# A change to a kernel

A Trainium2 kernel in raw Bass. Each change is traced through the code before it is run; then its result is given, and at the end why.

## The inputs

The reference program's inputs, by name, type and shape:

~~~text
L0_attn_a_x: float32 [16, 512, 256]
L0_attn_a_in_proj_w: float32 [256, 1024]
L0_attn_a_in_proj_b: float32 [1024]
L0_attn_a_conv_w: float32 [512, 1, 4]
L0_attn_a_conv_b: float32 [512]
L0_attn_a_x_proj_w: float32 [512, 544]
L0_attn_a_x_proj_b: float32 [544]
L0_attn_a_dt_proj_w: float32 [16, 512]
L0_attn_a_dt_proj_b: float32 [512]
L0_attn_a_D: float32 [512]
L0_attn_a_out_proj_w: float32 [512, 256]
L0_attn_a_out_proj_b: float32 [256]
L0_attn_b_w_q: float32 [256, 256]
L0_attn_b_w_k: float32 [256, 256]
L0_attn_b_w_v: float32 [256, 256]
L0_ffn_Wr: float32 [256, 8]
L0_ffn_W1: float32 [8, 256, 1024]
L0_ffn_b1: float32 [8, 1024]
L0_ffn_W2: float32 [8, 1024, 256]
L0_ffn_b2: float32 [8, 256]
~~~

## The kernel

This version passes the check below. Parts that the changes do not touch are left out, as marked.

~~~python
from contextlib import ExitStack
import numpy as np
import concourse.bass as bass
from concourse import mybir
ACT = mybir.ActivationFunctionType
ALU = mybir.AluOpType
AX = mybir.AxisListType
F32 = mybir.dt.float32
BF16 = mybir.dt.bfloat16
F32R = mybir.dt.float32r
U32 = mybir.dt.uint32
P = 128
B, T, C = 16, 512, 256
NT, NC = T // P, C // P
DI, NS, DC = 512, 16, 4
ND = DI // P
E, H, K = 8, 1024, 2
NH = H // P
CAP = int(T / E * 1.25)
HALF = B // 2
ROWS = HALF * CAP
NR = ROWS // P
SLOTS = 2 * E * ROWS
EPS = 1e-5
FAR = float(2 * SLOTS)
RESET = 1.0e4
GN = 4
NG = NS // GN
# ... lines 29 to 35 stand in the diff
        self.sem, self.per, self.ahead = sem, per, ahead
    def grant(self, eng):
        eng.sem_inc(self.sem, self.per * self.ahead)
    def at(self, row, n):
        value = (row + self.ahead) * self.per + n
        return max(value, 0) if isinstance(value, int) else value
# ... lines 42 to 48 left out
        self.norm = Norm(sb, sem, k, "r_norm")
# ... lines 50 to 60 left out
        self.steps = Count(sem("r_steps"), ROUTE_STEPS)
# ... lines 62 to 73 left out
        self.steps = Count(sem(name + "_steps"), NT + 6)
        self.rstd_ready = Count(sem(name + "_rstd_ready"), 1)
        self.ready = Count(sem(name + "_ready"), NT)
def norm_stats(dve, n, x, row):
    done = n.steps
    for j in range(NT):
        dve.bn_stats(n.stats[:, j, :], x[:, j, :]).then_inc(done.sem, 1)
    me, m2e, mo, m2o = (n.stats[:, :, i] for i in (1, 2, 4, 5))
    total, diff, sq, mean, var = (n.ln[:, i, :] for i in range(5))
    dve.wait_ge(done.sem, done.at(row, NT))
    dve.tensor_tensor(total, me, mo, ALU.add).then_inc(done.sem, 1)
    dve.tensor_tensor(diff, me, mo, ALU.subtract).then_inc(done.sem, 1)
    dve.scalar_tensor_tensor(sq, m2e, C * EPS, m2o, ALU.add, ALU.add).then_inc(done.sem, 1)
    dve.wait_ge(done.sem, done.at(row, NT + 3))
    dve.tensor_scalar(mean, total, 0.5, None, ALU.mult).then_inc(done.sem, 1)
    dve.scalar_tensor_tensor(diff, diff, 0.25, diff, ALU.mult, ALU.mult).then_inc(done.sem, 1)
    dve.wait_ge(done.sem, done.at(row, NT + 5))
    dve.scalar_tensor_tensor(var, sq, 1.0 / C, diff, ALU.mult, ALU.add).then_inc(done.sem, 1)
def norm_rstd(pool, n, row):
    pool.wait_ge(n.steps.sem, n.steps.at(row, NT + 6))
    pool.tensor_tensor(n.ln[:, 5, :], n.ln[:, 4, :], n.k.minus_half[:], ALU.pow).then_inc(n.rstd_ready.sem, 1)
# ... lines 95 to 187 left out
        r.k.slots, bass.IndirectOffsetOnAxis(ap=r.send[:, n:n + 1], axis=0), r.xn[:, n // K, :], None,
# ... lines 189 to 193 left out
def build_kit(nc, ctx, w):
    k = Kit()
    def sb(name, shape, dt=F32):
        return ctx.enter_context(nc.sbuf_tensor(name, shape, dt))
    def sem(name):
        return ctx.enter_context(nc.semaphore(name))
    k.ident, k.identb = sb("ident", [P, P]), sb("identb", [P, P], BF16)
    k.earlier, k.ones = sb("earlier", [P, P], BF16), sb("ones", [P, P], BF16)
    k.future = sb("future", [P, T], BF16)
    k.iota_e, k.row_base = sb("iota_e", [P, E]), sb("row_base", [P, B])
    k.minus_half = sb("minus_half", [P, NT])
# ... lines 205 to 226 stand in the diff
            pool.affine_select(out=k.earlier[:], in_=k.earlier[:], compare_op=ALU.is_ge, fill=1.0, base=0,
                               pattern=[[-1, P]], channel_multiplier=1).then_inc(shaped, 1)
            pool.affine_select(out=k.future[:, T - P:], in_=k.future[:, T - P:], compare_op=ALU.is_ge, fill=-1.0e30, base=0,
                               pattern=[[-1, P]], channel_multiplier=1).then_inc(shaped, 1)
            pool.iota(k.iota_e[:], [[1, E]], base=0, channel_multiplier=0,
                      allow_small_or_imprecise_dtypes=True).then_inc(shaped, 1)
            pool.iota(k.row_base[:], [[E * ROWS, 2], [CAP, HALF]], base=0, channel_multiplier=0,
                      allow_small_or_imprecise_dtypes=True).then_inc(shaped, 1)
            pool.wait_ge(shaped, 6)
        @block.sync
        def _(sp):
# ... lines 238 to 250 stand in the diff
        def sb(name, shape, dt=F32):
            return ctx.enter_context(nc.sbuf_tensor(name, shape, dt))
        def sem(name):
            return ctx.enter_context(nc.semaphore(name))
# ... lines 255 to 257 left out
        b_db, w_conv, b_conv = sb("b_db", [48, 1]), sb("w_conv", [P, ND, DC]), sb("b_conv", [P, ND])
        d_skip, b_out = sb("d_skip", [P, ND]), sb("b_out", [P, C])
        xt, xnT = sb("xt", [P, NT, C]), sb("xnT", [P, NC, T])
        norm = Norm(sb, sem, k, "norm")
        xc = sb("xc", [P, ND, DC - 1 + T])
        hx, th = sb("hx", [P, ND, T]), sb("th", [P, 2, T])
# ... lines 264 to 267 left out
        da, dbu, hs = (sb(n, [P, DEEP, SN, T]) for n in ("da", "dbu", "hs"))
        x1 = sb("x1", [P, NT, C])
        ys = ctx.enter_context(nc.psum_tensor("ys", [P, ND, T], F32))
        ring = ctx.enter_context(nc.psum_tensor("ring", [P, 2, T], F32))
        ob = ctx.enter_context(nc.psum_tensor("ob", [P, 2, T], F32))
# ... lines 273 to 279 stand in the diff
        x1_based = Count(sem("x1_based"), 1)
        TJ, IJ, SJ = 0, NC, NC + ND
        DJ = SJ + 2
        UJ = [SJ + 1] + [DJ + ND + m for m in range(ND - 1)]
        ZJ = UJ[-1] + 1
        JOBS = ZJ + ND
# ... lines 286 to 292 stand in the diff
        da_ready, dbu_ready = Count(sem("da_ready"), STEPS), Count(sem("dbu_ready"), STEPS)
        scanned, summed = Count(sem("scanned"), STEPS), Count(sem("summed"), STEPS)
        added = Count(sem("added"), len(ADDED))
# ... lines 296 to 298 left out
        def load_consts(sp):
# ... lines 300 to 312 left out
            sp.dma_start(w_dt[NS:NS + 1, :], w["dt_proj_b"].rearrange("(a n) -> a n", a=1)).then_inc(loaded, 16)
            sp.wait_ge(bias_one, 2)
            sp.dma_start(b_db[0:NS, :], w["x_proj_b"][0:NS].rearrange("(n a) -> n a", a=1)).then_inc(loaded, 16)
            sp.dma_start(b_db[32:48, :], w["x_proj_b"][NS:2 * NS].rearrange("(n a) -> n a", a=1)).then_inc(loaded, 16)
        def load_x(sp, row):
            sp.wait_ge(job_mm.sem, job_mm.at(row - 1, TJ + NC))
            sp.dma_start(xt[:], w["x"][row].rearrange("(j p) c -> p j c", p=P)).then_inc(x_ld.sem, 16)
        def load_x1(sp, row):
            sp.wait_ge(r.norm.ready.sem, r.norm.ready.at(row - 1, NT))
            sp.wait_ge(x1_st.sem, x1_st.at(row - 1, 16))
            sp.dma_start(x1[:], w["x"][row].rearrange("(j p) c -> p j c", p=P)).then_inc(x1_ld.sem, 16)
# ... lines 324 to 329 stand in the diff
        def spread_b(sp, row, par, g):
            if g == 0:
                sp.wait_ge(b_st.sem, b_st.at(row, 16))
                sp.sem_inc(sp_held, 1)
            sp.wait_ge(dbu_ready.sem, dbu_ready.at(row, (g - 1) * STEPS // NG))
            src = k.b_rows[par, g * GN:(g + 1) * GN, :].rearrange("n t -> (n t)").partition_broadcast(P)
            sp.dma_start(bb[:, g % 2].rearrange("p n t -> p (n t)"), src).then_inc(bb_ld[g].sem, 16)
# ... lines 337 to 342 left out
        def input_step(pool, row, par, s):
# ... lines 344 to 349 left out
            pool.tensor_tensor(dbu[:, s % DEEP], du[:, par, dt, :].unsqueeze(1).to_broadcast([P, SN, T]),
                               bb[:, g % 2, part * SN:(part + 1) * SN, :], ALU.mult).then_inc(dbu_ready.sem, 1)
        def turned(act, row, par, c):
            act.wait_ge(job_mm.sem, job_mm.at(row, TJ + c + 1))
            act.activation(xnT[:, c, :], ring[:, (par + TJ + c) % 2, :], ACT.Copy).then_inc(job_ev.sem, 1)
        def conv_input(act, row, par, m):
            act.wait_ge(job_mm.sem, job_mm.at(row, IJ + m + 1))
# ... lines 357 to 364 stand in the diff
                act.wait_ge(xc_ready.sem, xc_ready.at(row, m - 1))
            act.activation(th[:, m % 2, :], hx[:, m, :], ACT.Tanh).then_inc(thx_ready.sem, 1)
        def gate_input(act, row, par, m):
            act.wait_ge(job_mm.sem, job_mm.at(row, ZJ + m + 1))
            act.wait_ge(o_mm.sem, o_mm.at(row - 2, 2))
            act.activation(sz[:, par, m, :], ring[:, (par + ZJ + m) % 2, :], ACT.Identity, bias=b_z[:, m:m + 1],
                           scale=0.5).then_inc(job_ev.sem, 1)
        def tanh_z(act, row, par, m):
            act.wait_ge(job_ev.sem, job_ev.at(row, ZJ + m + 1))
# ... lines 374 to 382 left out
        def u_bias(act, row, par, m):
            act.wait_ge(job_mm.sem, job_mm.at(row, UJ[m] + 1))
            act.wait_ge(ys_read.sem, ys_read.at(row - 2, ND))
            act.activation(u[:, par, m, :], ring[:, (par + UJ[m]) % 2, :], ACT.Identity,
                           bias=b_u[:, m:m + 1]).then_inc(job_ev.sem, 1)
# ... lines 388 to 394 left out
        def log_part(act, row):
            act.wait_ge(exp_done.sem, exp_done.at(row, 1))
            act.activation(tail_of_xc, tail_of_xc, ACT.Ln, bias=1.0).then_inc(log_done.sem, 1)
        def decay_step(act, row, par, s):
# ... lines 399 to 402 left out
            for i in range(SN):
                ins = act.activation(da[:, s % DEEP, i, :], delta[:, par, dt, :], ACT.Exp,
# ... lines 405 to 416 stand in the diff
            dve.wait_ge(thx_ready.sem, thx_ready.at(row, m + 1))
            dve.scalar_tensor_tensor(hx[:, m, :], th[:, m % 2, :], 1.0, hx[:, m, :], ALU.add,
                                     ALU.mult).then_inc(xc_ready.sem, 1)
        def silu_z(dve, row, par, m):
            dve.wait_ge(thz_ready.sem, thz_ready.at(row, m + 1))
            dve.scalar_tensor_tensor(sz[:, par, m, :], th[:, m % 2, :], 1.0, sz[:, par, m, :], ALU.add,
                                     ALU.mult).then_inc(sz_ready.sem, 1)
# ... lines 424 to 522 left out
        def is_row(row, n):
            return isinstance(row, int) and row == n
        def last(row):
            return is_row(row, B - 1)
        def first(row):
            return is_row(row, 0)
        with nc.Block() as block:
            @block.sync
            def _(sp):
# ... lines 532 to 536 left out
                def one_row(row, par):
# ... lines 538 to 541 left out
                    if not first(row):
                        store_x1(sp, row - 1)
                    load_x1(sp, row)
                    spread_b(sp, row, par, 3)
# ... lines 546 to 551 stand in the diff
            @block.gpsimd
            def _(pool):
                pool.memset(w_dt[:], 0.0).then_inc(dt_cleared, 1)
                pool.memset(b_db[:], 0.0).then_inc(bias_one, 1)
                pool.wait_ge(bias_one, 1)
                pool.affine_select(out=b_db[:], in_=b_db[:], compare_op=ALU.not_equal, fill=1.0, base=-NS,
                                   pattern=[[0, 1]], channel_multiplier=1).then_inc(bias_one, 1)
                pool.memset(w_x[:, :, DI + NS:DI + 32], 0.0).then_inc(cleared, 1)
                pool.memset(xc[:, :, 0:DC - 1], 0.0).then_inc(cleared, 1)
                pool.wait_ge(loaded, 16 * CONSTS)
                norm_rstd(pool, norm, 0)
                def one_row(row, par):
                    for s in range(STEPS):
                        input_step(pool, row, par, s)
                        if s == 4 and not last(row):
                            norm_rstd(pool, norm, row + 1)
                        if s == 20 and not first(row):
# ... lines 569 to 574 stand in the diff
                for n in range(NT * K):
                    route_send(pool, r, B - 2, n)
                norm_rstd(pool, r.norm, B - 1)
# ... lines 578 to 581 left out
            def _(act):
                act.wait_ge(loaded, 16 * CONSTS)
                act.wait_ge(halved, 3)
                def first_part(row, par, s):
                    if s == 8:
                        for c in range(NC):
                            turned(act, row, par, c)
# ... lines 589 to 594 stand in the diff
                        delta_b(act, row, par)
# ... lines 596 to 608 left out
                def one_row(row, par):
                    for s in range(STEPS):
# ... lines 611 to 617 left out
                        if not last(row):
                            first_part(row + 1, 1 - par, s)
                        if not first(row):
# ... lines 621 to 627 stand in the diff
                    route_turned(act, r, B - 1, c)
                route_exp(act, r, B - 1)
            @block.vector
            def _(dve):
                dve.wait_ge(loaded, 16 * CONSTS)
                dve.wait_ge(cleared, 2)
                dve.tensor_scalar(b_z[:], b_in[:, ND:], 0.5, None, ALU.mult).then_inc(halved, 1)
                dve.tensor_scalar(w_conv[:], w_conv[:], 0.5, None, ALU.mult).then_inc(halved, 1)
                dve.tensor_scalar(b_conv[:], b_conv[:], 0.5, None, ALU.mult).then_inc(halved, 1)
                dve.wait_ge(halved, 3)
                def first_part(row, par, s):
                    if s == 0:
                        dve.wait_ge(x_ld.sem, x_ld.at(row, 16))
                        norm_stats(dve, norm, xt, row)
                    if s == 3:
                        norm_apply(dve, norm, xt, xt, row)
                    for m in range(ND):
                        if s == (8, 10, 12, 13)[m]:
# ... lines 646 to 654 stand in the diff
                def one_row(row, par):
                    for s in range(STEPS):
                        scan_step(dve, row, s)
                        if s - 1 in ADDED:
# ... lines 659 to 664 left out
                        if not first(row):
# ... lines 666 to 669 left out
                            if s == 16:
# ... lines 671 to 679 stand in the diff
                        if s in (28, 30):
# ... lines 681 to 691 left out
            def _(pe):
# ... lines 693 to 712 left out
                def one_row(row, par):
                    for s in range(STEPS):
# ... lines 715 to 717 left out
                        if not first(row):
# ... lines 719 to 721 left out
                            if s == 21:
                                for c in range(NC):
# ... lines 724 to 730 stand in the diff
                rows(pe, one_row)
# ... lines 732 to 737 left out
class Mixer:
    def __init__(self, sb, sem, name, k, copies, ahead, first=0):
        self.k, self.copies, self.first = k, copies, first
# ... lines 741 to 745 left out
        self.steps = Count(sem(name + "_steps"), 1 + NT * K, ahead)
def mix_fetch(pool, x, row, nth, copy):
    turn = row - x.first
# ... lines 749 to 758 left out
    done, turn = x.steps, row - x.first
# ... lines 760 to 768 left out
def experts_phase(nc, k, w, name, out=None):
    with ExitStack() as ctx:
        def sb(n, shape, dt=F32):
            return ctx.enter_context(nc.sbuf_tensor(f"{name}_{n}", shape, dt))
        def sem(n):
            return ctx.enter_context(nc.semaphore(f"{name}_{n}"))
        TURNS = 2 * E
        HN = 2
        HW = ROWS // HN
# ... lines 778 to 784 stand in the diff
        rows = sb("rows", [P, 2, NR, C])
        rowsT_hi, rowsT_lo = (sb(n, [P, NC, ROWS], F32R) for n in ("rowsT_hi", "rowsT_lo"))
        h = sb("h", [P, HB, ROWS])
        hT_hi, hT_lo = (sb(n, [P, NH, ROWS], F32R) for n in ("hT_hi", "hT_lo"))
# ... lines 789 to 792 left out
        if out is not None:
# ... lines 794 to 826 stand in the diff
        def weight_low(pool, turn, par, piece):
# ... lines 828 to 836 stand in the diff
                        mm = pe.transpose(tbank[:, job, r * P:(r + 1) * P], rows[:, par, r, job * P:(job + 1) * P],
                                          k.ident[:])
                else:
                    pe.wait_ge(t_lo.sem, t_lo.at(turn, 1))
                    for c in range(NC):
                        mm = pe.transpose(tbank[:, 0, c * P:(c + 1) * P], rows[:, par, 4, c * P:(c + 1) * P], k.ident[:])
                mm.then_inc(t_mm.sem, 1)
        def turned_part(t, job):
# ... lines 845 to 857 stand in the diff
                dve.tensor_tensor(low, bank, high.bitcast(F32), ALU.subtract).then_inc(t_lo.sem, 1)
        def first_product(pe, turn, par):
            for m in range(NH):
                for n in range(HN):
# ... lines 862 to 868 stand in the diff
                        pe.matmul(hbank[:, job % 4, 0:HW], w1_hi[:, par, c, ws], rowsT_hi[:, c, rs], start=(c == 0), stop=False)
                        pe.matmul(hbank[:, job % 4, 0:HW], w1_hi[:, par, c, ws], rowsT_lo[:, c, rs], start=False, stop=False)
                        mm = pe.matmul(hbank[:, job % 4, 0:HW], w1_lo[:, par, c, ws], rowsT_hi[:, c, rs], start=False,
                                       stop=(c == NC - 1))
                    mm.then_inc(h_mm.sem, 1)
        def relu(act, turn, par, m):
            for n in range(HN):
# ... lines 876 to 878 left out
                act.activation(h[:, m % HB, n * HW:(n + 1) * HW], hbank[:, job % 4, 0:HW], ACT.Relu,
                               bias=b1[:, par, m:m + 1]).then_inc(h_ev.sem, 1)
        def split_hidden(dve, turn, m):
            dve.wait_ge(h_ev.sem, h_ev.at(turn, (m + 1) * HN))
            dve.tensor_copy(hT_hi[:, m, :], h[:, m % HB, :]).then_inc(h_hi.sem, 1)
# ... lines 884 to 891 stand in the diff
                        pe.wait_ge(h_lo.sem, h_lo.at(turn, m + 1))
                    bank, rs = ybank[:, (par + r) % 2, 0:C], slice(r * P, (r + 1) * P)
                    pe.matmul(bank, hT_hi[:, m, rs], w2_hi[:, par, m, :], start=(m == 0), stop=False)
# ... lines 895 to 924 stand in the diff
                one_turn(2 * pair + 1, pair + 1, 1, None)
            with eng.Fori(E // 2, E - 1) as pair:
                one_turn(2 * pair, pair, 0, 2 * pair - E)
                one_turn(2 * pair + 1, pair + 1, 1, 2 * pair + 1 - E)
            one_turn(TURNS - 2, E - 1, 0, HALF - 2)
            one_turn(TURNS - 1, E, 1, HALF - 1)
        def last(turn):
            return isinstance(turn, int) and turn == TURNS - 1
        def mixes(row):
            return out is not None and row is not None
# ... lines 935 to 964 stand in the diff
                    act.wait_ge(b1_ready.sem, b1_ready.at(turn, 1))
# ... lines 966 to 972 stand in the diff
            @block.vector
            def _(dve):
                t_lo.grant(dve)
                h_lo.grant(dve)
                y_ev.grant(dve)
                if out is not None:
                    mixer.steps.grant(dve)
                turned_low(dve, 0)
                def one_turn(turn, next_pair, par, row):
# ... lines 982 to 989 stand in the diff
            @block.gpsimd
# ... lines 991 to 1009 stand in the diff
    with ExitStack() as ctx:
        def sb(name, shape, dt=F32):
            return ctx.enter_context(nc.sbuf_tensor("a_" + name, shape, dt))
        def sem(name):
            return ctx.enter_context(nc.semaphore("a_" + name))
        GAMMA = 1.0 / float(np.sqrt(np.float32(C)))
        wq, wk, wv = (sb(n, [P, NC, C]) for n in ("wq", "wk", "wv"))
        xa, x2 = sb("xa", [P, NT, C]), sb("x2", [P, 2, NT, C])
        xn, xnT = sb("xn", [P, NT, C]), sb("xnT", [P, NC, T])
        qT, kT, v = sb("qT", [P, NC, T]), sb("kT", [P, NC, T]), sb("v", [P, NT, C])
        top, bias = sb("top", [P, NT]), sb("bias", [P, NT])
# ... lines 1021 to 1028 left out
        mixer = Mixer(sb, sem, "mix", k, 1, 0)
        norm = Norm(sb, sem, k, "norm")
        loaded = sem("loaded")
# ... lines 1032 to 1038 left out
        def load_x(sp, row):
            sp.wait_ge(mixer.steps.sem, mixer.steps.at(row - 1, 1 + NT * K))
            sp.dma_start(xa[:], k.x1[row].rearrange("(j p) c -> p j c", p=P)).then_inc(x_ld.sem, 16)
# ... lines 1042 to 1047 left out
        def row_max(dve, row, i):
            dve.wait_ge(s_mm.sem, s_mm.at(row, i + 1))
            dve.tensor_reduce(top[:, i:i + 1], sbank[:, i % 2, 0:(i + 1) * P], AX.X, ALU.max).then_inc(max_ready.sem, 1)
            dve.wait_ge(max_ready.sem, max_ready.at(row, 2 * i + 1))
            dve.tensor_scalar(bias[:, i:i + 1], top[:, i:i + 1], -GAMMA, None, ALU.mult).then_inc(max_ready.sem, 1)
# ... lines 1053 to 1067 left out
        def qkv_copy(act, row, job):
            act.wait_ge(qkv_mm.sem, qkv_mm.at(row, job + 1))
            dst = (qT[:, job, :] if job < NC else kT[:, job - NC, :] if job < 2 * NC
# ... lines 1071 to 1075 left out
        def probs(act, row, i):
# ... lines 1077 to 1082 left out
            act.activation(pr[:, i % 2, 0:(i + 1) * P], sbank[:, i % 2, 0:(i + 1) * P], ACT.Exp, bias=bias[:, i:i + 1],
                           scale=GAMMA, accum_out=total[:, i:i + 1]).then_inc(exp_ready.sem, 1)
# ... lines 1085 to 1156 left out
        def is_row(row, n):
            return isinstance(row, int) and row == n
        with nc.Block() as block:
            @block.sync
            def _(sp):
                load_x(sp, 0)
                for t, n in ((wq, "w_q"), (wk, "w_k"), (wv, "w_v")):
                    sp.dma_start(t[:], w[n].rearrange("(k p) n -> p k n", p=P)).then_inc(loaded, 16)
# ... lines 1165 to 1172 left out
            def _(pool):
# ... lines 1174 to 1189 stand in the diff
                pool.wait_ge(r.sent.sem, r.sent.at(B - 1, 16 * NT * K))
# ... lines 1191 to 1219 left out
            def _(dve):
                add_ffn(dve, 0, 0)
# ... lines 1222 to 1228 stand in the diff
                    if not is_row(row, 0):
                        route_best(dve, r, row - 1)
                    if not is_row(row, 0):
                        route_slots(dve, r, row - 1)
# ... lines 1233 to 1241 stand in the diff
                    norm_stats(dve, r.norm, x3, row)
# ... lines 1243 to 1250 stand in the diff
            @block.tensor
            def _(pe):
                for c in range(NC):
                    turn(pe, 0, c)
                pe.wait_ge(loaded, 48)
# ... lines 1256 to 1291 left out
def combine_phase(nc, k, out):
    with ExitStack() as ctx:
        def sb(name, shape, dt=F32):
            return ctx.enter_context(nc.sbuf_tensor("c_" + name, shape, dt))
        def sem(name):
            return ctx.enter_context(nc.semaphore("c_" + name))
        xa, xo = sb("xa", [P, 2, NT, C]), sb("xo", [P, 2, NT, C])
        mixer = Mixer(sb, sem, "mix", k, 2, 2, first=HALF)
        x_ld = [Count(sem(f"x_ld{i}"), 16) for i in range(2)]
        stored = [Count(sem(f"stored{i}"), 16, ahead=1) for i in range(2)]
# ... lines 1302 to 1362 left out
~~~

## The check

Each version is built for the chip and then run in the instruction-level simulator with its race detector on. The run must end, and the outputs must be finite and agree with the reference within bounds. A version can fail by a data race, a semaphore race, a deadlock, NaN or inf, wrong values, a read of memory that it has not written, or a refusal by the build. The simulator fills memory that was never written with NaN and refuses most reads of bytes that still belong to an earlier tile.

## Change 1, to the kernel above

~~~diff
--- before.py
+++ after.py
@@ -29,7 +29,7 @@
 SN = 2
 STEPS = NS // SN * ND
 DEEP = 4
-ADDED = (5, 9, 16, 17, 18, 19, 20, 21, 22, 23, 26, 27)
+ADDED = (5, 9, 17, 18, 19, 20, 21, 22, 23, 26, 27)
 XW = DI + 48
 class Count:
     def __init__(self, sem, per, ahead=0):
@@ -205,22 +205,20 @@
     k.w_router = sb("w_router", [P, NC, E])
     k.b1 = sb("b1", [P, 2 * E, NH])
     k.share, k.fetch = sb("share", [P, B, NT * K]), sb("fetch", [P, B, NT * K], U32)
-    zero = sb("zero", [P, 4 * C])
+    k.zero = sb("zero", [P, 4 * C])
     def dram(name, shape):
         return nc.dram_tensor(name, shape, F32, kind="Internal").ap()
     k.slots, k.results = dram("slots", (SLOTS, C)), dram("results", (SLOTS, C))
     k.x1, k.x3 = dram("x_after_mamba", (B, T, C)), dram("x_after_attention", (B, T, C))
     k.b_rows = dram("b_rows", (2, NS, T))
-    made, shaped, loaded, zeroed = sem("made"), sem("shaped"), sem("kit_loaded"), sem("slots_zeroed")
-    zero_ready = sem("zero_ready")
+    made, shaped, loaded = sem("made"), sem("shaped"), sem("kit_loaded")
     with nc.Block() as block:
         @block.gpsimd
         def _(pool):
             for t, v in ((k.ident, 0.0), (k.identb, 0.0), (k.earlier, 0.0), (k.ones, 1.0), (k.future, 0.0),
-                         (k.minus_half, -0.5)):
+                         (k.minus_half, -0.5), (k.zero, 0.0)):
                 pool.memset(t[:], v).then_inc(made, 1)
-            pool.memset(zero[:], 0.0).then_inc(zero_ready, 1)
-            pool.wait_ge(made, 6)
+            pool.wait_ge(made, 7)
             for t in (k.ident, k.identb):
                 pool.affine_select(out=t[:], in_=t[:], compare_op=ALU.not_equal, fill=1.0, base=0,
                                    pattern=[[-1, P]], channel_multiplier=1).then_inc(shaped, 1)
@@ -238,13 +236,7 @@
             sp.dma_start(k.w_router[:], w["Wr"].rearrange("(k p) e -> p k e", p=P)).then_inc(loaded, 16)
             for turn in range(2 * E):
                 sp.dma_start(k.b1[:, turn, :], columns(w["b1"][turn % E])).then_inc(loaded, 16)
-            sp.wait_ge(zero_ready, 1)
-            per = 4 * P
-            for i in range(SLOTS // per):
-                sp.dma_start(k.slots[i * per:(i + 1) * per].rearrange("(p r) c -> p (r c)", p=P),
-                             zero[:]).then_inc(zeroed, 16)
             sp.wait_ge(loaded, 16 * (1 + 2 * E))
-            sp.wait_ge(zeroed, 16 * (SLOTS // per))
     return k
 def mamba_phase(nc, k, w):
     with ExitStack() as ctx:
@@ -273,7 +265,7 @@
         tail_of_xc = xc[:, :, DC - 1:]
         r = Router(sb, sem, k, [ob[:, 0, :], ob[:, 1, :]], ob[:, 0, :], ob[:, 1, :])
         loaded, cleared, dt_cleared, halved = sem("loaded"), sem("cleared"), sem("dt_cleared"), sem("halved")
-        bias_one = sem("bias_one")
+        bias_one, zeroed = sem("bias_one"), sem("zeroed")
         x_ld, x1_ld, x1_st = Count(sem("x_ld"), 16), Count(sem("x1_ld"), 16), Count(sem("x1_st"), 16)
         b_st, sp_held = Count(sem("b_st"), 16), sem("sp_held")
         bb_ld = [Count(sem(f"bb_ld{g}"), 16) for g in range(NG)]
@@ -286,7 +278,7 @@
         job_mm, job_ev = Count(sem("job_mm"), JOBS), Count(sem("job_ev"), JOBS)
         thx_ready, xc_ready = Count(sem("thx_ready"), ND), Count(sem("xc_ready"), ND)
         thz_ready, sz_ready = Count(sem("thz_ready"), ND), Count(sem("sz_ready"), ND)
-        conv = Count(sem("conv"), ND * DC)
+        conv_tap, conv = Count(sem("conv_tap"), ND), Count(sem("conv"), ND * (DC - 1))
         exp_done, log_done = Count(sem("exp_done"), 1), Count(sem("log_done"), 1)
         delta_ready, du_ready = Count(sem("delta_ready"), ND), Count(sem("du_ready"), ND)
         reset_ready = Count(sem("reset_ready"), ND)
@@ -324,6 +316,12 @@
         def store_x1(sp, row):
             sp.wait_ge(x1_ready.sem, x1_ready.at(row, 2))
             sp.dma_start(k.x1[row].rearrange("(j p) c -> p j c", p=P), x1[:]).then_inc(x1_st.sem, 16)
+        ZR = 4 * P
+        ZN = SLOTS // ZR
+        def clear_slots(sp, half):
+            for i in range(half * ZN // 2, (half + 1) * ZN // 2):
+                sp.dma_start(k.slots[i * ZR:(i + 1) * ZR].rearrange("(p r) c -> p (r c)", p=P),
+                             k.zero[:]).then_inc(zeroed, 16)
         def store_b(sp, row, par):
             sp.wait_ge(job_ev.sem, job_ev.at(row, SJ + 1))
             sp.dma_start(k.b_rows[par], db[32:48, :]).then_inc(b_st.sem, 16)
@@ -357,8 +355,13 @@
             act.wait_ge(delta_ready.sem, delta_ready.at(row - 1, ND))
             act.activation(xc[:, m, DC - 1:], ring[:, (par + IJ + m) % 2, :], ACT.Identity,
                            bias=b_in[:, m:m + 1]).then_inc(job_ev.sem, 1)
+        def conv_first(act, row, m):
+            act.wait_ge(job_ev.sem, job_ev.at(row, IJ + m + 1))
+            act.wait_ge(job_mm.sem, job_mm.at(row - 1, UJ[-1] + 1))
+            act.activation(hx[:, m, :], xc[:, m, 0:T], ACT.Identity, bias=b_conv[:, m:m + 1],
+                           scale=w_conv[:, m, 0:1]).then_inc(conv_tap.sem, 1)
         def tanh_x(act, row, m):
-            act.wait_ge(conv.sem, conv.at(row, DC * (m + 1)))
+            act.wait_ge(conv.sem, conv.at(row, (DC - 1) * (m + 1)))
             if m < 2:
                 act.wait_ge(sz_ready.sem, sz_ready.at(row - 1, m + 3))
             else:
@@ -405,12 +408,10 @@
                                      scale=-float(g * GN + part * SN + i + 1))
             ins.then_inc(da_ready.sem, 1)
         def conv_step(dve, row, m):
-            dve.wait_ge(job_ev.sem, job_ev.at(row, IJ + m + 1))
-            dve.wait_ge(job_mm.sem, job_mm.at(row - 1, UJ[-1] + 1))
-            dve.tensor_scalar(hx[:, m, :], xc[:, m, 0:T], w_conv[:, m, 0:1], b_conv[:, m:m + 1],
-                              ALU.mult, ALU.add).then_inc(conv.sem, 1)
+            dve.wait_ge(conv_tap.sem, conv_tap.at(row, m + 1))
             for t in range(1, DC):
-                dve.wait_ge(conv.sem, conv.at(row, DC * m + t))
+                if t > 1:
+                    dve.wait_ge(conv.sem, conv.at(row, (DC - 1) * m + t - 1))
                 dve.scalar_tensor_tensor(hx[:, m, :], xc[:, m, t:t + T], w_conv[:, m, t:t + 1], hx[:, m, :],
                                          ALU.mult, ALU.add).then_inc(conv.sem, 1)
         def silu_x(dve, row, m):
@@ -546,6 +547,8 @@
                     if not last(row):
                         store_b(sp, row + 1, 1 - par)
                         spread_b(sp, row + 1, 1 - par, 0)
+                    if first(row) or is_row(row, 1):
+                        clear_slots(sp, row)
                 rows(sp, one_row)
                 store_x1(sp, B - 1)
                 sp.wait_ge(x1_st.sem, x1_st.at(B - 1, 16))
@@ -569,6 +572,8 @@
                             norm_rstd(pool, r.norm, row - 1)
                         if s == 22:
                             add_out_bias(pool, row)
+                        if s == STEPS - 1 and is_row(row, 1):
+                            pool.wait_ge(zeroed, 16 * ZN)
                         if 1 <= s < 1 + NT * K and not (first(row) or is_row(row, 1)):
                             route_send(pool, r, row - 2, s - 1)
                 rows(pool, one_row)
@@ -589,6 +594,8 @@
                     for m in range(ND):
                         if s == 9 + m:
                             conv_input(act, row, par, m)
+                        if s == (9, 11, 13, 14)[m]:
+                            conv_first(act, row, m)
                         if s == (12, 14, 16, 17)[m]:
                             tanh_x(act, row, m)
                     if s == 20:
@@ -621,7 +628,7 @@
                             if s == 24:
                                 for c in range(NC):
                                     route_turned(act, r, row - 1, c)
-                            if s == 30:
+                            if s == 31:
                                 route_exp(act, r, row - 1)
                 rows(act, one_row)
                 for c in range(NC):
@@ -646,9 +653,9 @@
                             conv_step(dve, row, m)
                         if s == (10, 12, 14, 15)[m]:
                             silu_x(dve, row, m)
-                        if s == 24 + m // 2:
+                        if s == 25 + m // 2:
                             softplus(dve, row, par, m)
-                        if m < ND - 1 and s == 25 + 2 * m:
+                        if m < ND - 1 and s == 26 + 2 * m:
                             step_input(dve, row, par, m)
                 for s in range(STEPS):
                     first_part(0, 0, s)
@@ -671,9 +678,9 @@
                                 route_stats(dve, row - 1)
                             if s == 19:
                                 route_norm(dve, r, x1, row - 1)
-                            if s == 26:
+                            if s == 27:
                                 route_best(dve, r, row - 1)
-                            if s == 29:
+                            if s == 30:
                                 route_slots(dve, r, row - 1)
                         if not last(row):
                             first_part(row + 1, 1 - par, s)
@@ -724,7 +731,7 @@
                                     route_transpose(pe, r, row - 1, c)
                             if s == 24:
                                 route_logits(pe, r, row - 1)
-                            if s == 27:
+                            if s == 28:
                                 route_places(pe, r, row - 1)
                         if not last(row):
                             first_part(row + 1, 1 - par, s)
@@ -778,7 +785,7 @@
         TJ = 3
         WP = 4
         HB = 4
-        w1, w2 = sb("w1", [P, NC, H]), sb("w2", [P, NH, C])
+        w1, w2 = sb("w1", [P, 2, NC, H]), sb("w2", [P, NH, C])
         w1_hi, w1_lo = (sb(n, [P, 2, NC, H], F32R) for n in ("w1_hi", "w1_lo"))
         w2_hi, w2_lo = (sb(n, [P, 2, NH, C], F32R) for n in ("w2_hi", "w2_lo"))
         b1, b2 = sb("b1", [P, 2, NH]), sb("b2", [P, 2, C])
@@ -794,33 +801,36 @@
             xa, xo = sb("xa", [P, 2, NT, C]), sb("xo", [P, 2, NT, C])
             mixer = Mixer(sb, sem, "mix", k, 1, 1)
             x_ld = [Count(sem(f"x_ld{i}"), 16) for i in range(2)]
-            xo_st, xo_free = Count(sem("xo_st"), 16), Count(sem("xo_free"), 1, ahead=2)
-        w_loaded = Count(sem("w_loaded"), 32)
+            xo_st = [Count(sem(f"xo_st{i}"), 16, ahead=1) for i in range(2)]
+        w1_loaded, w2_loaded = [Count(sem(f"w1_loaded{i}"), 16) for i in range(2)], Count(sem("w2_loaded"), 16)
         loaded = [Count(sem(f"loaded{i}"), 32) for i in range(2)]
-        w_hi, w_lo = Count(sem("w_hi"), 2 * WP), Count(sem("w_lo"), 2 * WP, ahead=1)
-        stored, y_free = Count(sem("stored"), 16), Count(sem("y_free"), 1, ahead=2)
+        w_hi, w_lo = Count(sem("w_hi"), 2 * WP), Count(sem("w_lo"), 2 * WP, ahead=2)
+        stored, y_free = Count(sem("stored"), 16), Count(sem("y_free"), 1, ahead=1)
         b1_ready = Count(sem("b1_ready"), 1)
         t_mm, t_hi, t_lo = Count(sem("t_mm"), TJ), Count(sem("t_hi"), TJ), Count(sem("t_lo"), TJ, ahead=1)
         h_mm, h_ev = Count(sem("h_mm"), NH * HN), Count(sem("h_ev"), NH * HN, ahead=1)
         h_hi, h_lo = Count(sem("h_hi"), NH), Count(sem("h_lo"), NH, ahead=1)
         y_mm, y_ev = Count(sem("y_mm"), NR, ahead=2), Count(sem("y_ev"), NR, ahead=2)
         def load(sp, turn, par, e):
-            sp.wait_ge(w_lo.sem, w_lo.at(turn - 1, 2 * WP))
-            for dst, src in ((w1[:], w["W1"][e].rearrange("(k p) h -> p k h", p=P)),
-                             (w2[:], w["W2"][e].rearrange("(m p) c -> p m c", p=P))):
-                sp.dma_start(dst, src).then_inc(w_loaded.sem, 16)
+            sp.wait_ge(w_lo.sem, w_lo.at(turn - 2, WP))
+            sp.dma_start(w1[:, par], w["W1"][e].rearrange("(k p) h -> p k h", p=P)).then_inc(w1_loaded[par].sem, 16)
             sp.wait_ge(y_ev.sem, y_ev.at(turn - 2, NR))
             for dst, src in ((rows[:, par], k.slots[bass.ds(turn * ROWS, ROWS)].rearrange("(r p) c -> p r c", p=P)),
                              (b2[:, par], w["b2"][e].partition_broadcast(P))):
                 sp.dma_start(dst, src).then_inc(loaded[par].sem, 16)
+            sp.wait_ge(w_lo.sem, w_lo.at(turn - 1, 2 * WP))
+            sp.dma_start(w2[:], w["W2"][e].rearrange("(m p) c -> p m c", p=P)).then_inc(w2_loaded.sem, 16)
         def weight_piece(piece, par):
             if piece < WP:
                 c, at = piece // (WP // NC), slice(piece % (WP // NC) * (H * NC // WP), (piece % (WP // NC) + 1) * (H * NC // WP))
-                return w1[:, c, at], w1_hi[:, par, c, at], w1_lo[:, par, c, at]
+                return w1[:, par, c, at], w1_hi[:, par, c, at], w1_lo[:, par, c, at]
             at = slice((piece - WP) * (NH // WP), (piece - WP + 1) * (NH // WP))
             return w2[:, at], w2_hi[:, par, at], w2_lo[:, par, at]
-        def weight_high(act, turn, par, piece):
-            act.wait_ge(w_loaded.sem, w_loaded.at(turn, 32))
+        def weight_high(act, turn, pair, par, piece):
+            if piece == 0:
+                act.wait_ge(w1_loaded[par].sem, w1_loaded[par].at(pair, 16))
+            elif piece == WP:
+                act.wait_ge(w2_loaded.sem, w2_loaded.at(turn, 16))
             act.wait_ge(y_mm.sem, y_mm.at(turn - 2, NR))
             full, high, low = weight_piece(piece, par)
             act.activation(high, full, ACT.Copy).then_inc(w_hi.sem, 1)
@@ -828,9 +838,10 @@
             pool.wait_ge(w_hi.sem, w_hi.at(turn, piece + 1))
             full, high, low = weight_piece(piece, par)
             pool.tensor_tensor(low, full, high.bitcast(F32), ALU.subtract).then_inc(w_lo.sem, 1)
-        def turn_rows(pe, turn, pair, par):
-            pe.wait_ge(loaded[par].sem, loaded[par].at(pair, 32))
-            for job in range(TJ):
+        def turn_rows(pe, turn, pair, par, jobs):
+            if 0 in jobs:
+                pe.wait_ge(loaded[par].sem, loaded[par].at(pair, 32))
+            for job in jobs:
                 if job < 2:
                     pe.wait_ge(t_lo.sem, t_lo.at(turn - 1, TJ - job))
                     for r in range(4):
@@ -845,13 +856,13 @@
             if job < 2:
                 return t[:, job, 0:512], tbank[:, job, :]
             return t[:, :, 512:ROWS], tbank[:, 0, 0:NC * P].rearrange("p (c t) -> p c t", t=P)
-        def turned_high(act, turn):
-            for job in range(TJ):
+        def turned_high(act, turn, jobs=range(TJ)):
+            for job in jobs:
                 act.wait_ge(t_mm.sem, t_mm.at(turn, job + 1))
                 high, bank = turned_part(rowsT_hi, job)
                 act.activation(high, bank, ACT.Copy).then_inc(t_hi.sem, 1)
-        def turned_low(dve, turn):
-            for job in range(TJ):
+        def turned_low(dve, turn, jobs=range(TJ)):
+            for job in jobs:
                 dve.wait_ge(t_hi.sem, t_hi.at(turn, job + 1))
                 high, bank = turned_part(rowsT_hi, job)
                 low, bank = turned_part(rowsT_lo, job)
@@ -862,7 +873,7 @@
                     job = m * HN + n
                     if job == 0:
                         pe.wait_ge(t_lo.sem, t_lo.at(turn, TJ))
-                        pe.wait_ge(w_lo.sem, w_lo.at(turn, 2 * WP))
+                        pe.wait_ge(w_lo.sem, w_lo.at(turn, WP))
                     pe.wait_ge(h_ev.sem, h_ev.at(turn, job - 3))
                     for c in range(NC):
                         ws, rs = slice(m * P, (m + 1) * P), slice(n * HW, (n + 1) * HW)
@@ -884,8 +895,10 @@
             dve.wait_ge(h_hi.sem, h_hi.at(turn, m + 1))
             dve.tensor_tensor(hT_lo[:, m, :], h[:, m % HB, :], hT_hi[:, m, :].bitcast(F32),
                               ALU.subtract).then_inc(h_lo.sem, 1)
-        def second_product(pe, turn, par):
-            for r in range(NR):
+        def second_product(pe, turn, par, parts):
+            if 0 in parts:
+                pe.wait_ge(w_lo.sem, w_lo.at(turn, 2 * WP))
+            for r in parts:
                 pe.wait_ge(y_ev.sem, y_ev.at(turn, r - 1))
                 for m in range(NH):
                     if r == 0:
@@ -895,30 +908,29 @@
                     pe.matmul(bank, hT_hi[:, m, rs], w2_lo[:, par, m, :], start=False, stop=False)
                     mm = pe.matmul(bank, hT_lo[:, m, rs], w2_hi[:, par, m, :], start=False, stop=(m == NH - 1))
                 mm.then_inc(y_mm.sem, 1)
-        def second_bias(dve, turn, par):
-            dve.wait_ge(y_free.sem, y_free.at(turn - 2, 1))
-            for r in range(NR):
+        def second_bias(dve, turn, par, parts):
+            if 0 in parts:
+                dve.wait_ge(y_free.sem, y_free.at(turn - 2, 1))
+            for r in parts:
                 dve.wait_ge(y_mm.sem, y_mm.at(turn, r + 1))
                 dve.tensor_tensor(y[:, par, r, :], ybank[:, (par + r) % 2, 0:C], b2[:, par, :],
                                   ALU.add).then_inc(y_ev.sem, 1)
         def store(pool, turn, par):
+            pool.wait_ge(stored.sem, stored.at(turn - 1, 16))
+            pool.sem_inc(y_free.sem, 1)
             pool.wait_ge(y_ev.sem, y_ev.at(turn, NR))
             pool.dma_start(k.results[bass.ds(turn * ROWS, ROWS)].rearrange("(r p) c -> p r c", p=P),
                            y[:, par]).then_inc(stored.sem, 16)
-            pool.wait_ge(stored.sem, stored.at(turn, 16))
-            pool.sem_inc(y_free.sem, 1)
         def load_x(sp, row, nth, par):
             sp.wait_ge(mixer.steps.sem, mixer.steps.at(row - 2, 1 + NT * K))
             sp.dma_start(xa[:, par], k.x3[bass.ds(row, 1)].rearrange("a (j p) c -> p (a j) c", p=P)).then_inc(x_ld[par].sem, 16)
         def mix_row(dve, row, nth, par):
             dve.wait_ge(x_ld[par].sem, x_ld[par].at(nth, 16))
-            dve.wait_ge(xo_free.sem, xo_free.at(row - 2, 1))
+            dve.wait_ge(xo_st[par].sem, xo_st[par].at(nth - 1, 16))
             mix(dve, mixer, row, row, 0, xa[:, par], xo[:, par])
-        def store_row(pool, row, par):
-            pool.wait_ge(mixer.steps.sem, mixer.steps.at(row, 1 + NT * K))
-            pool.dma_start(out[bass.ds(row, 1)].rearrange("a (j p) c -> p (a j) c", p=P), xo[:, par]).then_inc(xo_st.sem, 16)
-            pool.wait_ge(xo_st.sem, xo_st.at(row, 16))
-            pool.sem_inc(xo_free.sem, 1)
+        def store_row(sp, row, par):
+            sp.wait_ge(mixer.steps.sem, mixer.steps.at(row, 1 + NT * K))
+            sp.dma_start(out[bass.ds(row, 1)].rearrange("a (j p) c -> p (a j) c", p=P), xo[:, par]).then_inc(xo_st[par].sem, 16)
         def turns(eng, one_turn):
             with eng.Fori(0, E // 2) as pair:
                 one_turn(2 * pair, pair, 0, None)
@@ -935,30 +947,48 @@
         with nc.Block() as block:
             @block.sync
             def _(sp):
+                if out is not None:
+                    for par in range(2):
+                        xo_st[par].grant(sp)
                 with sp.Fori(0, E // 2) as pair:
                     for par in range(2):
                         load(sp, pair * 2 + par, par, pair * 2 + par)
-                with sp.Fori(0, E // 2) as pair:
+                for par in range(2):
+                    load(sp, E + par, par, par)
+                    if out is not None:
+                        load_x(sp, par, 0, par)
+                with sp.Fori(1, E // 2) as pair:
                     for par in range(2):
                         load(sp, E + pair * 2 + par, par, pair * 2 + par)
-                        if mixes(pair):
+                        if out is not None:
                             load_x(sp, pair * 2 + par, pair, par)
+                            store_row(sp, pair * 2 + par - 2, par)
+                if out is not None:
+                    for par in range(2):
+                        store_row(sp, HALF - 2 + par, par)
+                    for par in range(2):
+                        sp.wait_ge(xo_st[par].sem, xo_st[par].at(HALF // 2 - 1, 16))
             @block.tensor
             def _(pe):
                 y_mm.grant(pe)
-                turn_rows(pe, 0, 0, 0)
+                turn_rows(pe, 0, 0, 0, range(TJ))
                 def one_turn(turn, next_pair, par, row):
                     first_product(pe, turn, par)
                     if not last(turn):
-                        turn_rows(pe, turn + 1, next_pair, 1 - par)
-                    second_product(pe, turn, par)
+                        turn_rows(pe, turn + 1, next_pair, 1 - par, range(TJ - 1))
+                    second_product(pe, turn, par, range(2))
+                    if not last(turn):
+                        turn_rows(pe, turn + 1, next_pair, 1 - par, range(TJ - 1, TJ))
+                    second_product(pe, turn, par, range(2, NR))
                 turns(pe, one_turn)
             @block.scalar
             def _(act):
                 h_ev.grant(act)
-                for piece in range(2 * WP):
-                    weight_high(act, 0, 0, piece)
+                for piece in range(WP):
+                    weight_high(act, 0, 0, 0, piece)
                 turned_high(act, 0)
+                for piece in range(WP, 2 * WP):
+                    weight_high(act, 0, 0, 0, piece)
                 def one_turn(turn, next_pair, par, row):
                     act.activation(b1[:, par, :], k.b1[:, bass.ds(turn, 1), :].rearrange("p a m -> p (a m)"),
                                    ACT.Copy).then_inc(b1_ready.sem, 1)
@@ -966,7 +996,7 @@
                     for m in range(NH):
                         relu(act, turn, par, m)
                         if not last(turn):
-                            weight_high(act, turn + 1, 1 - par, m)
+                            weight_high(act, turn + 1, next_pair, 1 - par, m)
                     if not last(turn):
                         turned_high(act, turn + 1)
                 turns(act, one_turn)
@@ -982,8 +1012,11 @@
                     for m in range(NH):
                         split_hidden(dve, turn, m)
                     if not last(turn):
-                        turned_low(dve, turn + 1)
-                    second_bias(dve, turn, par)
+                        turned_low(dve, turn + 1, range(TJ - 1))
+                    second_bias(dve, turn, par, range(2))
+                    if not last(turn):
+                        turned_low(dve, turn + 1, range(TJ - 1, TJ))
+                    second_bias(dve, turn, par, range(2, NR))
                     if mixes(row):
                         mix_row(dve, row, next_pair - E // 2 - par, par)
                 turns(dve, one_turn)
@@ -991,19 +1024,19 @@
             def _(pool):
                 w_lo.grant(pool)
                 y_free.grant(pool)
-                if out is not None:
-                    xo_free.grant(pool)
                 for piece in range(2 * WP):
                     weight_low(pool, 0, 0, piece)
                 def one_turn(turn, next_pair, par, row):
                     if not last(turn):
-                        for piece in range(2 * WP):
+                        for piece in range(WP):
                             weight_low(pool, turn + 1, 1 - par, piece)
                     if mixes(row):
+                        pool.wait_ge(stored.sem, stored.at(turn - 1, 16))
                         mix_fetch(pool, mixer, row, row, 0)
+                    if not last(turn):
+                        for piece in range(WP, 2 * WP):
+                            weight_low(pool, turn + 1, 1 - par, piece)
                     store(pool, turn, par)
-                    if mixes(row):
-                        store_row(pool, row, par)
                 turns(pool, one_turn)
                 pool.wait_ge(stored.sem, stored.at(TURNS - 1, 16))
 def attention_phase(nc, k, w):
@@ -1174,16 +1207,15 @@
                 mix_fetch(pool, mixer, 0, 0, 0)
                 norm_rstd(pool, norm, 0)
                 mix_fetch(pool, mixer, 1, 1, 0)
-                norm_rstd(pool, norm, 1)
                 def one_row(row, par):
                     if not (is_row(row, B - 2) or is_row(row, B - 1)):
                         mix_fetch(pool, mixer, row + 2, row + 2, 0)
+                    if not is_row(row, B - 1):
+                        norm_rstd(pool, norm, row + 1)
                     if not is_row(row, 0):
                         for n in range(NT * K):
                             route_send(pool, r, row - 1, n)
                     norm_rstd(pool, r.norm, row)
-                    if not (is_row(row, B - 2) or is_row(row, B - 1)):
-                        norm_rstd(pool, norm, row + 2)
                 rows(pool, one_row)
                 for n in range(NT * K):
                     route_send(pool, r, B - 1, n)
@@ -1222,7 +1254,6 @@
                 norm_stats(dve, norm, x2[:, 0], 0)
                 norm_apply(dve, norm, x2[:, 0], xn, 0)
                 add_ffn(dve, 1, 1)
-                norm_stats(dve, norm, x2[:, 1], 1)
                 def one_row(row, par):
                     row_max(dve, row, 0)
                     row_max(dve, row, 1)
@@ -1233,9 +1264,11 @@
                     row_max(dve, row, 2)
                     add_attention(dve, row, par, 0)
                     if not is_row(row, B - 1):
+                        norm_stats(dve, norm, x2[:, 1 - par], row + 1)
+                    row_max(dve, row, 3)
+                    if not is_row(row, B - 1):
                         dve.wait_ge(t_mm.sem, t_mm.at(row, NC))
                         norm_apply(dve, norm, x2[:, 1 - par], xn, row + 1)
-                    row_max(dve, row, 3)
                     for i in range(1, NT):
                         add_attention(dve, row, par, i)
                     dve.wait_ge(x3_ready.sem, x3_ready.at(row, NT))
@@ -1243,8 +1276,6 @@
                     route_norm(dve, r, x3, row)
                     if not (is_row(row, B - 2) or is_row(row, B - 1)):
                         add_ffn(dve, row + 2, par)
-                    if not (is_row(row, B - 2) or is_row(row, B - 1)):
-                        norm_stats(dve, norm, x2[:, par], row + 2)
                 rows(dve, one_row)
                 route_best(dve, r, B - 1)
                 route_slots(dve, r, B - 1)
~~~

### Trace

1. Hunks in order.
   - `ADDED` loses 16.
   - `k.zero` replaces `zero`, with `made` now at 7. The slot clearing moves into mamba as `clear_slots`, with semaphore `zeroed`.
   - `conv_first` on ScalarE takes tap 0 (`hx`, `xc`, `conv_tap`), and `conv` has 3 per m.
   - Routing, softplus and step_input move one step later.
   - Experts: `w1` gets two halves, `w1_loaded[par]` and `w2_loaded` are split, `w_lo` has ahead=2, and `y_free` has ahead=1.
   - `turn_rows`, `turned_*`, `second_product` and `second_bias` are cut into parts (`tbank`, `ybank`).
   - `store` is reordered. `store_row` moves to SP with `xo_st[par]`, and `mix_fetch` moves between weight pieces.
   - Attention: `norm_stats` and `norm_rstd` for row+1 move into the row.

2. Who clears the slots before the first send? SLOTS = 2\*8\*640 = 10240, ZR = 512, ZN = 20. Rows 0 and 1 clear i = 0..9 and 10..19, raising `zeroed` to 320. Pool waits for `16 * ZN` = 320 at s = 31 of row 1, and `route_send` starts at row 2. `k.zero` is set before `made` reaches 7, in the earlier block. The full count means that all the data landed, so this closes.

3. Does ScalarE read `xc[:, m, 0:T]` before the halo is cleared? It waits for `halved` 3. VectorE increments that only after `cleared` 2, so the wait covers the halo and the halved weights.
   `conv` values for row 0: m = 0 gives 1, 2, 3, and `tanh_x` waits for 3. The waits before t = 2 and t = 3 are 1 and 2. For m = 3 they are 10 and 11, and the end is 12. The tap before t = 1 is covered by `conv_tap.at(row, m + 1)`.

4. Can VectorE and ScalarE block each other there? VectorE step 8 waits for `conv_first(0)` at ScalarE step 9, and step 13 waits for ScalarE step 14. With DEEP = 4, decay 14 needs scan 10, already issued. `silu_x(1)` at step 12 needs `tanh_x(1)` at ScalarE step 14, which needs conv(1) from VectorE step 10. No cycle appears. The bodies for the dropped ADDED entry and the routing shifts are left out, and no printed line contradicts them.

5. `w1` slots: `w_lo` starts at 16. Load 0 waits for 0\*8+4 = 4. Load 2 waits for 20, which is turn 0's fourth low piece. Load 15 waits for 124. `w2` of turn 1 waits for 24, all of turn 0's pieces. `first_product(0)` waits for 20 and `second_product(0)` for 24. ScalarE takes `w1_loaded[par].at(pair, 16)` with next_pair equal to (turn+1)//2. These agree.

6. Does the split of turn_rows lock up? TensorE does jobs 0 and 1, parts 0 and 1, job 2, then parts 2 to 4. VectorE does low 0 and 1, bias 0 and 1, low 2, then bias 2 to 4. Job 2 waits for `t_lo` 1 of the turn, given before bias 0. Part 2 waits for `y_ev` 1, given before low 2. No cycle, and `tbank[:, 0]` is free when job 2 writes.

7. Space in the experts phase, where `w1` grows by 8192 bytes per partition:
   - w1 16384, w2 8192, four hi/lo weight tensors 65536, rows 10240, rowsT 10240, h 10240, hT 40960, b1 and b2 2112, y (if two halves of five) 10240: 174144.
   - xa and xo 16384 make 190528.
   - A mixer buffer of eight 1 KiB rows, its declaration left out, would make 198720.
   - The kit's printed tensors add 8112, giving about 206832 against about 208 KiB (the Trainium skill's SBUF page). No refusal follows from printed sizes.

8. `xo_st[par]`: the grant gives 16. Row par, nth = 0, waits for 16, and nth = 1 waits for 32, given by the store of the same half. The last wait is (3+1)\*16+16 = 80 = 16+4\*16. SP stores row 0 after load(10) and `load_x(2)`. Load(10) needs `w_lo(9, 8)`, which Pool gives in turn 8. Turn 8's fetch waits for `stored` of turn 7. No cycle.

9. `y` reuse. The code is `pool.wait_ge(stored.sem, stored.at(turn - 1, 16))`, then `pool.sem_inc(y_free.sem, 1)`, then the DMA out of `y[:, par]`. The grant gives 1. After store(t)'s increment the value is t+2, and it vouches for stored(t-1).
   VectorE waits for `y_free.at(turn - 2, 1)` = (turn-2+1)+1 = turn.
   - Turn 0 waits for 0, turn 1 for 1 (the grant).
   - Turn 2 waits for 2: store(0)'s increment, made after a wait for `stored` ≥ 0, and before store(0)'s DMA is even issued.
   - Turn 5 waits for 5: store(3)'s increment, which proves stored(2), yet turn 5 overwrites the half that store(3) reads.
   
   The old code gave t+3 after stored(t) and waited for turn+1, so turn 2 needed stored(0). The new wait is one short.

10. Does another chain put `second_bias(2)` behind the completion of store(0)? It waits for `y_mm` of turn 2. Those matmuls need `w_lo(2, 8)`, given by Pool in turn 1 after store(0) is issued, but before the `stored(0)` wait inside store(1). The row loads for turn 3 need `y_ev(1)` and `w_lo(1, 4)`. The high pieces for turn 3 need `y_mm(1)` and the W2 load, which needs `w_lo(2, 8)`. `w_lo(3)`, the first piece behind stored(0), is asked for only by `first_product(3)` and later loads. Printed waits on `stored` sit only in Pool's stream. Pool's issue order does not establish completion: the DMA page of the Trainium skill says only the full completion count shows that. So the DMA read of `y[:, 0]` and VectorE's write of it are unordered. From turn 8 on in the second call, the added `stored` wait before the fetch gates the upper `w_lo` pieces and may hide it, but turns 2 to 7 have no such wait.

11. Attention: `norm_stats(row+1)` reads `x2[:, 1 - par]`, added a row earlier. `norm_rstd(row+1)` waits for its steps before the sends, and `route_slots(row-1)` is issued earlier on VectorE. That closes.

12. Weighing: clearing, taps, split loads and split turns hold on the printed lines. The `y_free` wait is one increment short in each experts phase from turn 2. A race detector should report the write of `y[:, 0]` against the outgoing DMA. The transfer will usually be over by then in simulated time, so values alone might stay right; the missing order is the expected failure.

Verdict before the run: it fails with a data race (chance of passing: 13 in 100).

### Result

The version failed with a data race.

~~~text
RaceCondition: Single-core race (core 0)
WRITE(ffn1_y) without proper synchronization with prior op READ(ffn1_y) that updates ffn1_stored to 16, but this WRITE only waited on ffn1_stored >= 0. The prior op is SDMA packets on SWDGE queue 0 (qPoolDynamic) engines 0,1,2,3,4,5,6,7,8,9,10,11,12,13,14,15 (#128 on engine 0).
Prior Instruction I-10225 :  PL DMACopy out=[dt.float32@results_set:R[Pool_tmp_10223][[256, 128], [32768, 5], [1, 256]], R64[Pool_bcreg1_lo:Pool_bcreg1_hi]] in=[dt.float32@ffn1_y_set:[[2560, 128], [256, 5], [1, 256]], R64[Pool_bcreg1_lo:Pool_bcreg1_hi]] queue=qPoolDynamic mode=Copy oob_is_err=True cce_op=AluOpType.bypass single_packet=False ant_dge_precooked=False  update:S[ffn1_stored]+=16
Current Instruction I-9694 : DVE TensorTensor wait:S[ffn1_y_mm]>=R[DVE_tmp_9691] out=[dt.float32@ffn1_y_set:[[2560, 128], [1, 256]]] in=[dt.float32@ffn1_ybank_set:[[1024, 128], [1, 256]], dt.float32@ffn1_b2_set:[[512, 128], [1, 256]]] op=AluOpType.add  update:S[ffn1_y_ev]++1
~~~

## Trying a fix

Step 9 found it: I-9694, the `y` write, waits for `ffn1_stored` >= 0, not the 16 that I-10225, the DMA reading `y`, brings. `second_bias(turn)` needs `store(turn - 1)`'s `y_free` increment, made after `stored(turn - 2)`; the wait becomes `y_free.at(turn - 1, 1)`, value turn + 1.

~~~diff
--- before.py
+++ after.py
@@ -911,5 +911,5 @@
         def second_bias(dve, turn, par, parts):
             if 0 in parts:
-                dve.wait_ge(y_free.sem, y_free.at(turn - 2, 1))
+                dve.wait_ge(y_free.sem, y_free.at(turn - 1, 1))
             for r in parts:
                 dve.wait_ge(y_mm.sem, y_mm.at(turn, r + 1))
~~~

Turn 0 takes the grant, turn 1 waits for 2 from `store(0)`, and turn 2 waits for 3, given after `stored` reaches 16. That increment precedes `store(turn - 1)`'s own `y_ev` wait and follows only `w_lo` pieces that turn needs anyway, so no cycle appears in either experts phase. No space or other count changes. Left-out mamba bodies, `ADDED` and the mixer could still hide a second fault. Chance of passing: 86 in 100.

The patched version passed the check.

The run confirms that the new wait clears the race and that no second fault showed in the simulator; the patched version was not run on a chip. The patch cures the fault. "follows only `w_lo` pieces" is false: after those pieces the increment also follows the wait for `stored.at(turn - 2, 16)`, which is the completion that the write must have. In the second call `mix_fetch` stands before the upper `w_lo` pieces, which `second_product(turn)` waits for in any case, so `second_bias` was already behind it. Moving both the `stored` wait, again as `stored.at(turn, 16)`, and the increment back behind the DMA in `store` would also serve, but undoes part of the change.

## Why change 1 failed

The rule comes from the code: `second_bias` may overwrite a half of `y` only after the store that reads it has completed. In the passing kernel before the change, `store` waited for `stored.at(turn, 16)` before its increment, so turn 2's wait for 3 proved the store of turn 0. A chip run is exposed too, by the completion rule of step 10. Corruption there is not shown.

The trace in hindsight. Step 9 decided it, and its values recount correctly. Step 10 rightly found no other printed chain that orders `store(0)` before turn 2's write. It has a false aside: `w_lo(3)` "is asked for only by `first_product(3)` and later loads"; `second_product(3)` waits for `w_lo.at(turn, 2 * WP)` too, which does not alter the finding. Step 7's mixer buffer was a guess over a left-out declaration, and step 4's `DEEP` waits and dropped `ADDED` entry rest on left-out bodies. The pass of the patched version settles in the simulator the doubts on routing shifts, `xo_st` and split turns.

To carry over. When a completion wait moves from after a store to before the next one, recount which store's completion each free-slot increment proves, and compare the consumer's waited value for the first reuse of the same half.
